# A change to a kernel

A Trainium2 kernel in raw Bass. Each change is traced through the code before it is run; then its result is given, and at the end why.

## The inputs

From the reference program:

~~~python
kernel_name = 'mk_vit_tower_d2_tok_img768_r4_bd6747'
~~~

The reference program's inputs, by name, type and shape:

~~~text
x: float32 [16, 3, 96, 96]
L0_tok_ln_gamma: float32 [3840]
L0_tok_ln_beta: float32 [3840]
L0_tok_W: float32 [192, 3840]
L0_tok_b: float32 [192]
L0_attn_Wqkv: float32 [576, 192]
L0_attn_Wproj: float32 [192, 192]
L0_attn_bproj: float32 [192]
L0_attn_s_q: float32 []
L0_attn_s_k: float32 []
L0_attn_s_v: float32 []
L0_attn_s_attn: float32 []
L0_attn_s_after: float32 []
L0_ffn_router_w: float32 [192, 8]
L0_ffn_router_b: float32 [8]
L0_ffn_w1: float32 [8, 192, 512]
L0_ffn_w2: float32 [8, 192, 512]
L0_ffn_w3: float32 [8, 512, 192]
L1_attn_ln1_w: float32 [192]
L1_attn_ln1_b: float32 [192]
L1_attn_ln2_w: float32 [192]
L1_attn_ln2_b: float32 [192]
L1_attn_in_proj_w: float32 [902, 192]
L1_attn_conv_w: float32 [512, 4]
L1_attn_conv_b: float32 [512]
L1_attn_dt_bias: float32 [6]
L1_attn_A_log: float32 [6]
L1_attn_D_skip: float32 [6]
L1_attn_ssm_norm_w: float32 [384]
L1_attn_out_proj_w: float32 [192, 384]
L1_attn_fc1_w: float32 [768, 192]
L1_attn_fc2_w: float32 [192, 384]
L1_ffn_router_w: float32 [8, 192]
L1_ffn_Wg: float32 [8, 768, 192]
L1_ffn_Wu: float32 [8, 768, 192]
L1_ffn_Wd: float32 [8, 192, 768]
~~~

## The kernel

This version passes the check below. Parts that the changes do not touch are left out, as marked.

~~~python
from contextlib import ExitStack
import numpy as np
import concourse.bass as bass
from concourse import mybir
ALU = mybir.AluOpType
ACT = mybir.ActivationFunctionType
F32 = mybir.dt.float32
BF16 = mybir.dt.bfloat16
I32 = mybir.dt.int32
U32 = mybir.dt.uint32
AX = mybir.AxisListType
P = 128
IMGS, CH, SIDE, PATCH = 16, 3, 96, 16
GRID = SIDE // PATCH
NTOK = GRID * GRID
T = IMGS * NTOK
TT = (T + P - 1) // P
TPAD = TT * P
LAST = T - (TT - 1) * P
D, DH, DM = 192, 96, 2
HB = IMGS // 2 * NTOK
WIN = GRID + 1
NWIN = IMGS * WIN * WIN
NCH = CH * 2 * 4
NALL = NCH + CH * 2
RING = 12
KTOK = PATCH * PATCH * CH * 5
PAIRS = IMGS // 2
HEADS, HD = 12, 16
HH = HEADS // 2
QLO, QHI, AHI = -4.0, 3.0, 7.0
MAGIC = 12582912.0
EPS = 1e-5
E = 8
SSH, SSD, SSN = 6, 64, 64
DI = SSH * SSD
DC = 4
HP = DI // P
SEG = NTOK + DC - 1
M1_TILES = (T + E * (P - 1)) // P
M2_TILES = (2 * T + E * (P - 1)) // P
M1_H, M2_H = 512, 768
WARM_START, WARM_SCORES, WARM_SORTED, WARM_NORM = 8, 12, (7, 7), 14
WEFF = (3, 6, 9, 12)
TILE_BANK = (4, 5, 6, 7, 1)
SUMS = 8
DX = D + 2
ORDER = (TT - 1,) + tuple(range(TT - 1))
N_CONST = 42
W2 = 2 * HH * NTOK
SEGW = SSH * NTOK
def token_sums(eng, src, row, tot, step):
    w = src.rearrange("p y (r x) -> p (y r) x", x=WIN)
    step(eng.tensor_tensor(row[:].rearrange("p y r x -> p (y r) x"), w[:, :, 0:GRID], w[:, :, 1:WIN], ALU.add))
    r = row[:].rearrange("p y (b r) x -> p y b (r x)", r=WIN)
    t = tot[:, 0:T].rearrange("p (b n) -> p b n", n=NTOK)
    step(eng.tensor_tensor(t, r[:, 0, :, 0:NTOK], r[:, 0, :, GRID:GRID + NTOK], ALU.add))
    step(eng.tensor_tensor(t, t, r[:, 1, :, 0:NTOK], ALU.add))
    step(eng.tensor_tensor(t, t, r[:, 1, :, GRID:GRID + NTOK], ALU.add))
    for wy in range(2):
        for xh in range(2):
            half = slice(64 * xh, 64 * xh + 64)
            c = src[half, 1 - wy].rearrange("p (b r x) -> p b r x", r=WIN, x=WIN)
            c = c[:, :, wy:wy + GRID, 1 - xh:1 - xh + GRID]
            th = tot[half, 0:T].rearrange("p (b r x) -> p b r x", r=GRID, x=GRID)
            step(eng.tensor_tensor(th, th, c, ALU.add))
def build(nc, A, out):
    with ExitStack() as ctx:
        def sb(name, shape, dt=F32, scope=ctx):
            return scope.enter_context(nc.sbuf_tensor(name, shape, dt))
        ps = ctx.enter_context(nc.psum_tensor("ps", [P, 8, 512], F32))
        def row_of(b, n, parts=P):
            return ps[0:parts, b:b + n, :].rearrange("p b n -> p (b n)")
        def two_halves(b, parts=P):
            return ps[0:parts, b:b + 2, 0:HB]
        def scratch(name, rows, cols, dt):
            return nc.dram_tensor(name, (rows, cols), dt, kind="Internal").ap()
# ... lines 78 to 80 left out
        ident = sb("ident", [P, P])
# ... lines 82 to 97 left out
        neg_r = sb("neg_r", [P, P])
        tile_m = sb("tile_m", [P, M2_TILES])
        spare = sb("spare", [P, 2, M2_TILES])
        token_val = sb("token_val", [P, 2, TT, 4], BF16)
        ones8 = sb("ones8", [P, E])
        busy = sb("busy", [P, 512], BF16)
        wqkv = sb("wqkv", [DH, DM, 3 * D])
        wproj = sb("wproj", [DH, DM, D])
        bproj = sb("bproj", [P, D])
        scales = sb("scales", [P, 5])
        tok_b = sb("tok_b", [1, D])
        rw = [sb("rw1", [DH, DM, E]), sb("rw2", [DH, DM, E])]
        rb1 = sb("rb1", [P, E])
        inproj = sb("inproj", [DH, DM, 2 * DI + 2 * SSN + SSH])
        convw = sb("convw", [P, HP + 1, DC])
        convb = sb("convb", [P, HP + 1])
        dskip = sb("dskip", [P, HP])
        dtb = sb("dtb", [P, SSH])
        alog = sb("alog", [P, SSH])
        normw = sb("normw", [P, HP])
        outproj = sb("outproj", [P, HP, D])
        fc1 = sb("fc1", [DH, DM, 2 * DI])
        fc2 = sb("fc2", [P, HP, D])
        ln1 = sb("ln1", [DH, 2, DM])
        ln2 = sb("ln2", [DH, 2, DM])
        arena = ExitStack()
        xp = sb("xp", [P, RING, TPAD], scope=arena)
        arena.close()
        w12 = [sb(f"w12_{i}", [DH, DM, 2 * M2_H]) for i in range(2)]
        w3 = [sb(f"w3_{i}", [P, M2_H // P, D]) for i in range(2)]
        h = sb("h", [P, TT, D])
        hb = sb("hb", [P, TT, D])
        xn = sb("xn", [P, TT, D])
        xt = sb("xt", [DH, DM, TPAD])
        xtp = sb("xtp", [DH, DM, IMGS, 64])
        st6 = sb("st6", [P, TT, 6])
        mv = sb("mv", [P, TT, 2])
        std = sb("std", [P, TT])
        rstd = sb("rstd", [P, TT])
        std2 = sb("std2", [P, TT])
        rstd2 = sb("rstd2", [P, TT])
# ... lines 139 to 193 left out
        at = sb("at", [P, 2, 512], BF16, scope=arena)
# ... lines 195 to 234 left out
        S = {n: ctx.enter_context(nc.semaphore(n)) for n in """
# ... lines 236 to 248 left out
        MOE = (dict(n=M1_TILES, hid=M1_H, k=1, w12=A["m1_w12"], w3=A["m1_w3"], before=0),
               dict(n=M2_TILES, hid=M2_H, k=2, w12=A["m2_w12"], w3=A["m2_w3"], before=M1_TILES))
        for r in MOE:
            q = r["n"] // 4
            r["groups"] = [(0, 1), (1, q), (q, 2 * q), (2 * q, 3 * q), (3 * q, 4 * q)]
            r["group_of"] = [i for i, (lo, hi) in enumerate(r["groups"]) for _ in range(lo, hi)]
        N_ATT, N_SSM, N_FIRST = 16 * 7, 16 * 13, 14
        block = ctx.enter_context(nc.Block())
        @block.sync
        def _(sp):
            def load(dst, src, s):
                sp.dma_start(dst, src).then_inc(S[s], 16)
            load(gam[:], A["gam"], "d_gam")
            load(bet[:], A["bet"], "d_gam")
# ... lines 263 to 265 left out
                load(wall[:, k, :], A["w_sh"][:, k, :], ("d_w0", "d_w0b")[yh])
                load(xw[:, 0, yh], A["xw"][:, 0, yh], ("d_x0", "d_x0b")[yh])
            load(wall[:, NCH + 2:NALL, :], A["w_un"][:, 2:, :], "d_wub")
            for c in range(1, CH):
                load(wall[:, 8 * c:8 * c + 8, :], A["w_sh"][:, 8 * c:8 * c + 8, :], f"d_w{c}")
                load(xw[:, c], A["xw"][:, c], f"d_x{c}")
            for dst, name in ((wqkv, "wqkv"), (wproj, "wproj"), (bproj, "bproj"), (scales, "scales"),
                              (tok_b, "tok_b"), (rw[0], "rw1"), (rb1, "rb1")):
                load(dst[:], A[name], "d_att")
            for dst, name in ((rw[1], "rw2"), (inproj, "inproj"), (convw, "convw"), (convb, "convb"),
                              (dskip, "dskip"), (dtb, "dtb"), (alog, "alog"), (normw, "normw"),
                              (outproj, "outproj"), (fc1, "fc1"), (fc2, "fc2"), (ln1, "ln1"), (ln2, "ln2")):
                load(dst[:], A[name], "d_ssm")
            def experts_io(m):
                r = MOE[m]
                n, hid, before = r["n"], r["hid"], r["before"]
                def expert(j):
                    return sp.value_load(te[0:1, bass.ds(j, 1)], min_val=0, max_val=E - 1)
                def up_weights(e, b):
                    sp.dma_start(w12[b][:, :, 0:2 * hid],
                                 r["w12"][bass.ds(e, 1)].rearrange("e p m n -> (e p) m n")).then_inc(d_w12[b], 16)
                def down_weights(e, b):
                    sp.dma_start(w3[b][:, 0:hid // P, :],
                                 r["w3"][bass.ds(e, 1)].rearrange("e p c n -> (e p) c n")).then_inc(d_w3[b], 16)
                sp.wait_ge(S["v_xn"], TT * (2 if m == 0 else 6))
                load(token_x[m].rearrange("(t p) d -> p t d", p=P), xn[:], "d_tx")
                sp.wait_ge(S["v_te"], m + 1)
                e = expert(0)
                up_weights(e, 0)
                sp.wait_ge(S["d_xg0"], 16 * (m + 1))
                down_weights(e, 0)
                e = expert(1)
                up_weights(e, 1)
                down_weights(e, 1)
                with sp.Fori(1, n // 2) as i:
                    for b in range(2):
                        e = expert(i * 2 + b)
                        sp.wait_ge(S["p_gu"], i * 4 + (2 * b - 2 + 2 * before))
                        up_weights(e, b)
                        sp.wait_ge(S["p_y"], i * 2 + (b - 1 + before))
                        down_weights(e, b)
                for b in range(2):
                    sp.wait_ge(d_y[b], 8 * (n + before))
                for k in range(r["k"]):
                    y = token_y[m][k * TPAD:(k + 1) * TPAD, :].rearrange("(t p) d -> p t d", p=P)
                    s = ("d_yg", "d_yg2")[k]
                    load(yg[m][:, k, 0:TT - 1, :], y[:, 0:TT - 1], s)
                    load(yg[m][0:LAST, k, TT - 1, :], y[0:LAST, TT - 1], s)
# ... lines 314 to 324 left out
            def const(ins):
                made[0] += 1
                ins.then_inc(S["g_const"], 1)
                pool.wait_ge(S["g_const"], made[0])
# ... lines 329 to 348 left out
            def step(ins):
                n_sq[0] += 1
                ins.then_inc(S["g_sq"], 1)
                pool.wait_ge(S["g_sq"], n_sq[0])
# ... lines 353 to 384 left out
            def iota(out, pattern, base=0, channel_multiplier=0):
                const(g.iota(out, pattern=pattern, base=base, channel_multiplier=channel_multiplier,
                             allow_small_or_imprecise_dtypes=True))
# ... lines 388 to 410 left out
            def experts_io(m):
                r = MOE[m]
                n, before = r["n"], r["before"]
                pool.wait_ge(S["v_src"], m + 1)
                pool.wait_ge(S["d_tx"], 16 * (m + 1))
                for j in range(n):
                    g.indirect_dma_start(
                        xg[:, j, :], None, token_x[m],
                        bass.IndirectOffsetOnAxis(ap=src_id[:, j:j + 1], axis=0))\
                        .then_inc(S[f"d_xg{r['group_of'][j]}"], 16)
                pool.wait_ge(S["v_id"], m + 1)
                for j in range(n):
                    pool.wait_ge(S["a_y"], j + 1 + before)
                    g.indirect_dma_start(
                        token_y[m], bass.IndirectOffsetOnAxis(ap=row_id[:, j:j + 1], axis=0),
                        ysb[m][:, j % 2, :], None).then_inc(d_y[j % 2], 16)
# ... lines 427 to 450 left out
        def _(act):
            a = nc.scalar
            for c in range(CH):
                act.wait_ge(S[f"d_x{c}"], 16)
                for k in range(8):
# ... lines 456 to 468 left out
                    act.wait_ge(S["d_gam"], 32)
                    act.wait_ge(S["v_weff"], WEFF[n // 4 if n < 8 else c + 1] - 2)
                    a.activation(wall[:, n, :], wall[:, n, :], ACT.Copy, scale=bet[:, n:n + 1])\
                        .then_inc(S["a_beta"], 1)
# ... lines 473 to 480 left out
            for i, t in enumerate(ORDER):
# ... lines 482 to 485 left out
                a.activation(std[:, t:t + 1], mv[:, t, 1:2], ACT.Sqrt, bias=eps_t[:]).then_inc(S["a_std"], 1)
            def deviations(i, twice=False):
                for t in range(TT):
                    act.wait_ge(S["v_mv"], TT * (i - 1) + t + 1)
                    a.activation(std[:, t:t + 1], mv[:, t, 1:2], ACT.Sqrt,
                                 bias=eps2_t[:] if twice else eps_t[:], scale=1.0 + EPS if twice else 1.0)\
                        .then_inc(S["a_std"], 1)
            def transposed(i, padded=False, ln=None):
                act.wait_ge(S["p_tr"], 2 * i - 1)
                act.wait_ge(S["g_pad"], 2)
                src = row_of(0, 2, DH)[:, 0:T]
                dst = xt[:, 0, 0:T]
                if padded:
                    src = src.rearrange("p (b n) -> p b n", n=NTOK)
                    dst = xtp[:, 0, :, 0:NTOK]
                if ln is None:
                    a.copy(dst, src).then_inc(S["a_xt"], 1)
                else:
                    act.wait_ge(S["d_ssm"], N_SSM)
                    a.activation(dst, src, ACT.Identity, bias=ln[:, 1, 0:1],
                                 scale=ln[:, 0, 0:1]).then_inc(S["a_xt"], 1)
            transposed(1, padded=True)
            act.wait_ge(S["v_cs"], 3)
            for r in range(4):
                if r == 2:
                    act.wait_ge(S["p_v"], 1)
                    a.activation(vf[:].rearrange("p (b j) d -> p b (j d)", j=2), ps[:, 0:4, 0:2 * D], ACT.Identity,
                                 bias=magic_t[:], scale=rsc[:, 2:3]).then_inc(S["a_vf"], 1)
                act.wait_ge(S["p_qk"], r + 1)
                a.activation(qf[:, r, :].rearrange("p (b n) -> p b n", b=2), two_halves(4 + 2 * (r % 2), DH),
                             ACT.Identity,
                             bias=magic_t[0:DH, :], scale=rsc[0:DH, r // 2:r // 2 + 1]).then_inc(S["a_qf"], 1)
            act.wait_ge(S["g_pad"], 6)
            for j in range(PAIRS):
# ... lines 520 to 540 left out
                def gathered(i):
                    lo, hi = r["groups"][i]
                    act.wait_ge(S["p_gt"], 10 * m + 2 * i + 1)
                    a.copy(xgt[:, 0, lo * P:hi * P], ps[0:DH, 6, 0:(hi - lo) * P]).then_inc(S["a_gt"], 1)
                def silu(j, s):
                    act.wait_ge(S["p_gu"], j * 2 + (s + 1 + 2 * before))
                    a.activation(sg[:, s, 0:half], ps[:, 2 * s, 0:half], ACT.Silu).then_inc(S["a_sg"], 1)
                def result(j, b, stored=None):
                    act.wait_ge(S["p_y"], j + (1 + before))
                    if stored is not None:
                        act.wait_ge(d_y[b], stored * 16 + 8 * before)
                    a.copy(ysb[m][:, b, :], ps[:, 4 + b, 0:D]).then_inc(S["a_y"], 1)
# ... lines 553 to 629 left out
        def _(dve):
            v = nc.vector
            chain = [0]
            def link(ins):
                chain[0] += 1
                ins.then_inc(S["v_c"], 1)
                dve.wait_ge(S["v_c"], chain[0])
# ... lines 637 to 678 left out
            def moments(i, t):
                dve.wait_ge(S["p_ht"], i + 1)
                if i == 0:
                    dve.wait_ge(S["a_s1"], 1)
                link(v.tensor_scalar(negmu[:, t:t + 1], ps[:, TILE_BANK[t], D:D + 1], -1.0 / KTOK, None, ALU.mult))
                link(v.scalar_tensor_tensor(out=var[:, t:t + 1], in0=negmu[:, t:t + 1], scalar=negmu[:, t:t + 1],
                                            in1=mom[:, t:t + 1], op0=ALU.mult, op1=ALU.subtract))
                v.tensor_scalar(nvar[:, t:t + 1], var[:, t:t + 1], 0.0, None, ALU.min).then_inc(S["v_var"], 1)
# ... lines 687 to 700 left out
            def normalised_first(i, t):
                dve.wait_ge(S["a_std"], i + 1)
                v.reciprocal(rstd[:, t:t + 1], std[:, t:t + 1]).then_inc(S["v_rs"], 1)
                dve.wait_ge(S["v_rs"], i + 1)
                v.tensor_scalar(xn[:, t, :], h[:, t, :], mv[:, t, 0:1], rstd[:, t:t + 1],
                                ALU.subtract, ALU.mult).then_inc(S["v_xn"], 1)
            def statistics(i, t, src, between=None):
                v.bn_stats(st6[:, t, :], src[:, t, :]).then_inc(S["v_bn"], 1)
                if between is not None:
                    between()
                dve.wait_ge(S["v_bn"], TT * (i - 1) + t + 1)
                v.bn_aggr(mv[:, t, :], st6[:, t, :]).then_inc(S["v_mv"], 1)
            def layer_norm(i, tile, src, ready, base, stds, dst=xn):
                n_r = TT * (i - 1)
                def reciprocal(t):
                    dve.wait_ge(S["a_std"], stds + t + 1)
                    v.reciprocal(rstd[:, t:t + 1], std[:, t:t + 1]).then_inc(S["v_rs"], 1)
                def normalised(t):
                    dve.wait_ge(S["v_rs"], n_r + t + 1)
                    v.tensor_scalar(dst[:, t, :], src[:, t, :], mv[:, t, 0:1], rstd[:, t:t + 1],
                                    ALU.subtract, ALU.mult).then_inc(S["v_xn"], 1)
# ... lines 722 to 726 left out
                    statistics(i, t, src, None if t == 0 else lambda: normalised(t - 1))
                reciprocal(TT - 1)
                normalised(TT - 1)
            def transposed(i, padded=False, ln=None):
                dve.wait_ge(S["p_tr"], 2 * i)
                dve.wait_ge(S["g_pad"], 2)
                src = row_of(2, 2, DH)[:, 0:T]
                dst = xt[:, 1, 0:T]
                if padded:
                    src = src.rearrange("p (b n) -> p b n", n=NTOK)
                    dst = xtp[:, 1, :, 0:NTOK]
                if ln is None:
                    v.tensor_copy(dst, src).then_inc(S["v_xt"], 1)
                else:
                    dve.wait_ge(S["d_ssm"], N_SSM)
                    v.tensor_scalar(dst, src, ln[:, 0, 1:2], ln[:, 1, 1:2], ALU.mult, ALU.add)\
                        .then_inc(S["v_xt"], 1)
# ... lines 744 to 749 left out
            transposed(1, padded=True)
            v.reciprocal(rsc[:], scales[:]).then_inc(S["v_cs"], 1)
            link(v.tensor_tensor(c_sc[:, 2:3], scales[:, 0:1], scales[:, 1:2], ALU.mult))
            v.tensor_scalar(c_sc[:, 0:1], c_sc[:, 2:3], float(HD) ** -0.5 / NTOK, None, ALU.mult)\
# ... lines 754 to 758 left out
            for m in range(DM):
                dve.wait_ge(S["a_qf"], m + 1)
                link(v.tensor_scalar(qi[:, m, :], qf[:, m, :], MAGIC, QLO, ALU.subtract, ALU.max))
                for hh in range(HH):
                    v.tensor_scalar(qe[:, m, :, hh, :], qi[:, m, :].rearrange("p (b n) -> p b n", n=NTOK),
                                    QHI, head_mask[:, hh:hh + 1], ALU.min, ALU.mult).then_inc(S["v_qe"], 1)
            dve.wait_ge(S["a_vf"], 1)
            link(v.tensor_scalar(vc[:], vf[:], MAGIC, QLO, ALU.subtract, ALU.max))
# ... lines 767 to 796 left out
            def attended(t):
                dve.wait_ge(S["p_proj"], t + 1)
                v.scalar_tensor_tensor(out=h[:, t, :], in0=ps[:, TILE_BANK[t], 0:D], scalar=scales[:, 4:5],
                                       in1=hb[:, t, :], op0=ALU.mult, op1=ALU.add).then_inc(S["v_h"], 1)
# ... lines 801 to 884 left out
                def gathered(i):
                    lo, hi = r["groups"][i]
                    dve.wait_ge(S["p_gt"], 10 * m + 2 * i + 2)
                    v.tensor_copy(xgt[:, 1, lo * P:hi * P], ps[0:DH, 7, 0:(hi - lo) * P])\
                        .then_inc(S["v_gt"], 1)
                def product(j, s):
                    dve.wait_ge(S["a_sg"], j * 2 + (s + 1 + 2 * before))
                    v.tensor_tensor(ht[:, s, 0:half], sg[:, s, 0:half], ps[:, 2 * s + 1, 0:half], ALU.mult)\
                        .then_inc(S["v_ht"], 1)
# ... lines 894 to 906 left out
            def routed(t):
                rows = P if t < TT - 1 else LAST
                dve.wait_ge(S["d_yg"], 32)
                v.scalar_tensor_tensor(out=h[0:rows, t, :], in0=yg[0][0:rows, 0, t, :],
                                       scalar=gate[0:rows, 0, t:t + 1], in1=h[0:rows, t, :],
                                       op0=ALU.mult, op1=ALU.add).then_inc(S["v_h"], 1)
# ... lines 913 to 989 left out
            def scanned(t):
                dve.wait_ge(S["p_out"], t + 1)
                v.scalar_tensor_tensor(out=x2[:, t, :], in0=ps[:, TILE_BANK[t], 0:D],
                                       scalar=rstd2[:, t:t + 1], in1=xn[:, t, :], op0=ALU.mult, op1=ALU.add)\
                    .then_inc(S["v_x2"], 1)
# ... lines 995 to 1002 left out
            def fed_forward(t):
                dve.wait_ge(S["p_f2"], t + 1)
                v.tensor_tensor(h[:, t, :], ps[:, TILE_BANK[t], 0:D], hb[:, t, :], ALU.add)\
                    .then_inc(S["v_h"], 1)
# ... lines 1007 to 1017 left out
        def _(pe):
            mm = nc.tensor.matmul
            def keep_busy(bank, n):
                for _ in range(n):
                    mm(ps[:, bank, :], busy[:, 0:P], busy[:], start=True, stop=True)
            pe.wait_ge(S["g_const"], N_FIRST)
            keep_busy(0, WARM_START)
            def chunk(n, t):
                return mm(ps[:, TILE_BANK[t], 0:D + 1], xp[:, n % RING, t * P:t * P + P], weff[:, n, 0:D + 1],
                          start=(n == 0), stop=(n == NCH - 1))
# ... lines 1028 to 1050 left out
                    mm(ps[:, 3, D:2 * D], ones[:], acc[:, 0, :], start=True, stop=True)\
                        .then_inc(S["p_st"], 1)
            def transposes(i, src, count, order=tuple(range(TT))):
                for at_, t in enumerate(order):
                    pe.wait_ge(S["v_xn"], count + at_ + 1)
                    for m in range(DM):
                        ins = nc.tensor.transpose(row_of(2 * m, 2, DH)[:, t * P:t * P + P],
                                                  src[:, t, m * DH:m * DH + DH], ident[:])
                        if t == order[-1]:
                            ins.then_inc(S["p_tr"], 1)
                    if order[0] == 0:
                        keep_busy(TILE_BANK[t % 4], 2)
                    elif t == order[2]:
                        keep_busy(TILE_BANK[order[1]], 2)
                    elif t == order[3]:
                        keep_busy(TILE_BANK[order[2]], 3)
                pe.wait_ge(S["a_xt"], i)
                pe.wait_ge(S["v_xt"], i)
            def windows(m, b):
                return xtp[:, m, 8 * b:8 * b + 8, 0:NTOK]
            transposes(1, xn, 0, ORDER)
            pe.wait_ge(S["d_att"], N_ATT)
            for r in range(4):
                if r == 2:
                    for j in range(PAIRS):
                        for m in range(DM):
                            ins = mm(ps[:, j // 2, (j % 2) * D:(j % 2 + 1) * D],
                                     xtp[:, m, 2 * j:2 * j + 2, :].rearrange("p i n -> p (i n)"),
                                     wqkv[:, m, 2 * D:3 * D], start=(m == 0), stop=(m == 1))
                    ins.then_inc(S["p_v"], 1)
                if r >= 2:
                    pe.wait_ge(S["a_qf"], r - 1)
                for m in range(DM):
                    for b in range(2):
                        ins = mm(ps[0:DH, 4 + 2 * (r % 2) + b, 0:HB], wqkv[:, m, DH * r:DH * r + DH], windows(m, b),
                                 start=(m == 0), stop=(m == 1))
                ins.then_inc(S["p_qk"], 1)
            def scores(j):
                if j == 0:
                    pe.wait_ge(S["a_vf"], 1)
                    keep_busy(0, WARM_SCORES)
                    pe.wait_ge(S["v_qe"], 2 * HH)
                    pe.wait_ge(S["v_ki"], 2)
                    pe.wait_ge(S["a_qf"], 4)
                if j >= 3:
                    pe.wait_ge(S["v_pre"], j - 2)
                for i in range(2):
                    for m in range(DM):
                        ins = mm(ps[64 * i:64 * i + 64, 4 + j % 3, m * HH * NTOK:(m + 1) * HH * NTOK],
                                 ki[:, m, 2 * j + i, :],
                                 qe[:, m, 2 * j + i].rearrange("p h n -> p (h n)"), start=True, stop=True)
                ins.then_inc(S["p_sc"], 1)
            def attend(j):
                if j == 0:
                    pe.wait_ge(S["v_vi"], 2)
                pe.wait_ge(S["a_at"], j + 1)
                for i in range(2):
                    for hh in range(HEADS):
                        ins = mm(ps[64 * i:64 * i + 64, j // 2, (j % 2) * D + hh * HD:(j % 2) * D + (hh + 1) * HD],
                                 at[:, j % 2, hh * NTOK:hh * NTOK + 64], vi[:, i, j, hh * HD:(hh + 1) * HD],
                                 start=True, stop=True)
                ins.then_inc(S["p_av"], 1)
# ... lines 1113 to 1135 left out
            def experts(m_):
                r = MOE[m_]
                n, hid, before = r["n"], r["hid"], r["before"]
                tiles = hid // P // 2
                transposes(2 if m_ == 0 else 5, xn, TT if m_ == 0 else 5 * TT)
                for t in range(TT):
                    for m in range(DM):
                        ins = mm(ps[:, 6, t * E:t * E + E], xt[:, m, t * P:t * P + P], rw[m_][:, m, :],
                                 start=(m == 0), stop=(m == 1))
                ins.then_inc(S["p_lg"], 1)
                pe.wait_ge(S["v_oh"], m_ + 1)
                for t in range(TT):
                    for u in range(t):
                        mm(ps[:, 7, t * E:t * E + E], onesb[:], ohb[:, u, :], start=(u == 0), stop=False)
# ... lines 1150 to 1154 left out
                ins.then_inc(S["p_rk"], 1)
                pe.wait_ge(S["v_inv"], m_ + 1)
                for i in range(r["k"] * TT):
                    k = P if i % TT < TT - 1 else LAST
# ... lines 1159 to 1161 left out
                def gathered(i):
                    lo, hi = r["groups"][i]
                    lo1, hi1 = MOE[0]["groups"][i]
                    pe.wait_ge(S[f"d_xg{i}"], 16 * (hi - lo + m_ * (hi1 - lo1)))
                    if i >= 1:
                        pe.wait_ge(S["a_gt"], 5 * m_ + i)
                        pe.wait_ge(S["v_gt"], 5 * m_ + i)
                    for m in range(DM):
                        for c in range(hi - lo):
                            ins = nc.tensor.transpose(ps[0:DH, 6 + m, c * P:c * P + P],
                                                      xg[:, lo + c, m * DH:m * DH + DH], ident[:])
                        ins.then_inc(S["p_gt"], 1)
                pe.wait_ge(S["v_src"], m_ + 1)
                keep_busy(0, WARM_SORTED[m_])
                gathered(0)
                pe.wait_ge(S["a_gt"], 5 * m_ + 1)
                pe.wait_ge(S["v_gt"], 5 * m_ + 1)
                def up(j, b, s, wait=True):
                    if s == 0:
                        pe.wait_ge(d_w12[b], (j + (2 - b)) * 8 + 8 * before)
                    if wait:
                        pe.wait_ge(S["v_ht"], j * 2 + (s - 1 + 2 * before))
                    for g in range(2):
                        for c in range(tiles):
                            col = g * hid + (s * tiles + c) * P
                            for m in range(DM):
                                ins = mm(ps[:, 2 * s + g, c * P:c * P + P], w12[b][:, m, col:col + P],
                                         xgt[:, m, bass.ds(j * P, P)], start=(m == 0), stop=(m == 1))
                    ins.then_inc(S["p_gu"], 1)
                def down(j, b, s, wait=True):
                    pe.wait_ge(S["v_ht"], j * 2 + (s + 1 + 2 * before))
                    if s == 0:
                        pe.wait_ge(d_w3[b], (j + (2 - b)) * 8 + 8 * before)
                    if s == 0 and wait:
                        pe.wait_ge(S["a_y"], j + (before - 1))
                    for c in range(tiles):
                        ins = mm(ps[:, 4 + b, 0:D], ht[:, s, c * P:c * P + P], w3[b][:, s * tiles + c, :],
                                 start=(s == 0 and c == 0), stop=(s == 1 and c == tiles - 1))
                    if s == 1:
                        ins.then_inc(S["p_y"], 1)
                up(0, 0, 0, wait=False)
                up(0, 0, 1, wait=False)
                gathered(1)
                down(0, 0, 0, wait=False)
                for j in (1, 2):
                    if j == 1:
                        pe.wait_ge(S["a_gt"], 5 * m_ + 2)
                        pe.wait_ge(S["v_gt"], 5 * m_ + 2)
                    up(j, j % 2, 0)
                    if j == 2:
# ... lines 1212 to 1215 left out
                    down(j, j % 2, 0, wait=(j == 2))
                pe.wait_ge(S["a_gt"], 5 * m_ + 5)
                pe.wait_ge(S["v_gt"], 5 * m_ + 5)
                with pe.Fori(2, n // 2) as i:
                    for b in (1, 0):
# ... lines 1221 to 1228 left out
                down(n - 1, 1, 0)
                down(n - 1, 1, 1)
            experts(0)
            pe.wait_ge(S["v_h"], 2 * TT + 1)
            keep_busy(0, WARM_NORM)
            transposes(3, xn2, 2 * TT)
            for m in range(DM):
                for b in range(2):
                    ins = mm(ps[0:SSH, 6 + b, 0:HB], inproj[:, m, 2 * DI + 2 * SSN:], windows(m, b),
                             start=(m == 0), stop=(m == 1))
            ins.then_inc(S["p_dt"], 1)
            cols = (2 * DI, DI, DI + P, DI + 2 * P, 0, P, 2 * P)
            for s, c0 in enumerate(cols):
                if s == 1:
                    pe.wait_ge(S["a_dtr"], 1)
                    for j in range(PAIRS):
                        ins = nc.tensor.transpose(ps[:, 4, j * SSH:j * SSH + SSH],
                                                  dtr[:, 2 * j:2 * j + 2, :].rearrange("p i n -> p (i n)"),
                                                  ident[0:SSH, 0:SSH])
                    ins.then_inc(S["p_dt"], 1)
                if s == 2:
                    pe.wait_ge(S["v_u"], 2)
                if s >= 4:
                    pe.wait_ge(S["a_cp"], 2 * (s - 3))
                for m in range(DM):
                    for b in range(2):
                        ins = mm(ps[:, 2 * (s % 4) + b, 0:HB], inproj[:, m, c0:c0 + P], windows(m, b),
                                 start=(m == 0), stop=(m == 1))
                ins.then_inc(S["p_in"], 1)
            pe.wait_ge(S["g_av"], 1)
            pe.wait_ge(S["a_z"], 2)
            for j in range(PAIRS):
                ins = mm(ps[:, j // 2, (j % 2) * SEGW:(j % 2 + 1) * SEGW], later_blk[:],
                         av[:, j].rearrange("p h n -> p (h n)"), start=True, stop=True)
                if j % 2 == 1:
                    ins.then_inc(S["p_seg"], 1)
            pe.wait_ge(S["a_cp"], 8)
            pe.wait_ge(S["a_xs"], 2)
            for b in range(IMGS):
# ... lines 1268 to 1272 left out
            def token_major(j):
                if j == 1:
                    pe.wait_ge(S["v_gm"], 1)
                if j >= 2:
                    pe.wait_ge(S["v_dtx"], j - 1)
                for r in range(HP):
                    ins = nc.tensor.transpose(ps[:, 6 + j % 2, r * P:r * P + P],
                                              xst[:, r, 2 * j:2 * j + 2, :].rearrange("p i n -> p (i n)"),
                                              ident[:])
                ins.then_inc(S["p_xs"], 1)
            def scan(j):
# ... lines 1284 to 1286 left out
                pe.wait_ge(S["v_dtx"], j + 1)
                pe.wait_ge(S["v_mix" if j % 2 == 0 else "g_mix"], j // 2 + 1)
                for hh in range(SSH):
                    o = 64 * (hh % 2)
# ... lines 1291 to 1317 left out
                for r in range(HP):
                    ins = mm(ps[:, TILE_BANK[t], 0:D], yt[:, r, t * P:t * P + P], outproj[:, r, :],
                             start=(r == 0), stop=(r == HP - 1))
                ins.then_inc(S["p_out"], 1)
            pe.wait_ge(S["a_std"], 3 * TT + 2)
            transposes(4, xn, 4 * TT)
            for r in range(HP):
                if r == 2:
                    pe.wait_ge(S["v_fc"], 1)
                for g in range(2):
                    for m in range(DM):
                        for b in range(2):
                            ins = mm(ps[:, 4 * (r % 2) + 2 * g + b, 0:HB],
                                     fc1[:, m, g * DI + r * P:g * DI + r * P + P],
                                     xt[:, m, HB * b:HB * b + HB], start=(m == 0), stop=(m == 1))
                    ins.then_inc(S["p_fc"], 1)
            pe.wait_ge(S["v_fc"], HP)
            for t in range(TT):
                for r in range(HP):
                    ins = mm(ps[:, TILE_BANK[t], 0:D], ft[:, r, t * P:t * P + P],
                             fc2[:, r, :], start=(r == 0), stop=(r == HP - 1))
                ins.then_inc(S["p_f2"], 1)
            experts(1)
def _halves(w):
    return w.reshape(DM, DH, -1).transpose(1, 0, 2)
def _chunks(w):
    return w.reshape(-1, P, w.shape[-1]).transpose(1, 0, 2)
def _patch_rows(w):
    n = w.shape[0]
    w = w.reshape(n, 2, 8, 2, 8, 5, CH)
    sh = np.stack([w[..., s, :] for s in (1, 3, 4, 2)])
    sh = sh.transpose(4, 3, 5, 6, 2, 0, 1)
    sh = sh.reshape(P, NCH, n)
    un = w[..., 0, :]
    un = un[:, ::-1, :, ::-1]
    un = un.transpose(3, 2, 4, 5, 1, 0).reshape(P, CH * 2, n)
    return sh, un
def _rows(w):
    return np.broadcast_to(w.reshape(1, -1), (P, w.size))
def kernel(**inputs):
# ... lines 1358 to 1364 left out
    for name, src in (("gam", "L0_tok_ln_gamma"), ("bet", "L0_tok_ln_beta")):
# ... lines 1366 to 1381 left out
    L = "L1_attn_"
# ... lines 1383 to 1396 left out
    for name, arr in a.items():
        arrays["in_" + name] = np.ascontiguousarray(arr)
        aps[name] = nc.dram_tensor("in_" + name, arr.shape, mybir.dt.from_np(arr.dtype),
                                   kind="ExternalInput").ap()
    out = nc.dram_tensor("out_h", (T, D), F32, kind="ExternalOutput").ap()
# ... lines 1402 to 1405 left out
~~~

## The check

Each version is built for the chip and then run in the instruction-level simulator with its race detector on. The run must end, and the outputs must be finite and agree with the reference within bounds. A version can fail by a data race, a semaphore race, a deadlock, NaN or inf, wrong values, a read of memory that it has not written, or a refusal by the build. The simulator fills memory that was never written with NaN and refuses most reads of bytes that still belong to an earlier tile.

## Change 1, to the kernel above

~~~diff
--- before.py
+++ after.py
@@ -40,6 +40,7 @@
 M1_TILES = (T + E * (P - 1)) // P
 M2_TILES = (2 * T + E * (P - 1)) // P
 M1_H, M2_H = 512, 768
+REM = D - P
 WARM_START, WARM_SCORES, WARM_SORTED, WARM_NORM = 8, 12, (7, 7), 14
 WEFF = (3, 6, 9, 12)
 TILE_BANK = (4, 5, 6, 7, 1)
@@ -49,6 +50,13 @@
 N_CONST = 42
 W2 = 2 * HH * NTOK
 SEGW = SSH * NTOK
+SPLITS = ((0, P, slice(REM, P)), (REM, D, slice(0, REM)))
+Q_RUNS = ((0, 0, DH), (1, DH, 2 * DH), (0, 2 * DH, 3 * DH), (1, 3 * DH, 4 * DH))
+V_RUNS = ((0, 2 * D, 3 * D),)
+IN_RUNS = ((0, 0, 2 * P), (1, 2 * P, DI), (0, DI, DI + P), (1, DI + P, 2 * DI + P), (0, 2 * DI + P, 2 * DI + P + SSH))
+FC_RUNS = ((0, 0, DI), (1, DI, 2 * DI))
+RW_RUNS = ((0, 0, E),)
+IN_PAIRS = ((2 * DI + P, 2 * DI), (DI, DI + P), (0, DI + 2 * P), (P, 2 * P))
 def token_sums(eng, src, row, tot, step):
     w = src.rearrange("p y (r x) -> p (y r) x", x=WIN)
     step(eng.tensor_tensor(row[:].rearrange("p y r x -> p (y r) x"), w[:, :, 0:GRID], w[:, :, 1:WIN], ALU.add))
@@ -101,14 +109,15 @@
         token_val = sb("token_val", [P, 2, TT, 4], BF16)
         ones8 = sb("ones8", [P, E])
         busy = sb("busy", [P, 512], BF16)
-        wqkv = sb("wqkv", [DH, DM, 3 * D])
+        wqkv = sb("wqkv", [P, 2, 3 * D])
+        wv2 = sb("wv2", [P, 2, D])
         wproj = sb("wproj", [DH, DM, D])
         bproj = sb("bproj", [P, D])
         scales = sb("scales", [P, 5])
         tok_b = sb("tok_b", [1, D])
-        rw = [sb("rw1", [DH, DM, E]), sb("rw2", [DH, DM, E])]
+        rw = [sb("rw1", [P, 2, E]), sb("rw2", [P, 2, E])]
         rb1 = sb("rb1", [P, E])
-        inproj = sb("inproj", [DH, DM, 2 * DI + 2 * SSN + SSH])
+        inproj = sb("inproj", [P, 2, 2 * DI + 2 * SSN + SSH])
         convw = sb("convw", [P, HP + 1, DC])
         convb = sb("convb", [P, HP + 1])
         dskip = sb("dskip", [P, HP])
@@ -116,10 +125,10 @@
         alog = sb("alog", [P, SSH])
         normw = sb("normw", [P, HP])
         outproj = sb("outproj", [P, HP, D])
-        fc1 = sb("fc1", [DH, DM, 2 * DI])
+        fc1 = sb("fc1", [P, 2, 2 * DI])
         fc2 = sb("fc2", [P, HP, D])
-        ln1 = sb("ln1", [DH, 2, DM])
-        ln2 = sb("ln2", [DH, 2, DM])
+        ln1 = sb("ln1", [P, 2, 2])
+        ln2 = sb("ln2", [P, 2, 2])
         arena = ExitStack()
         xp = sb("xp", [P, RING, TPAD], scope=arena)
         arena.close()
@@ -128,8 +137,8 @@
         h = sb("h", [P, TT, D])
         hb = sb("hb", [P, TT, D])
         xn = sb("xn", [P, TT, D])
-        xt = sb("xt", [DH, DM, TPAD])
-        xtp = sb("xtp", [DH, DM, IMGS, 64])
+        xt = sb("xt", [P, 2, TPAD])
+        xtp = sb("xtp", [P, 2, IMGS, 64])
         st6 = sb("st6", [P, TT, 6])
         mv = sb("mv", [P, TT, 2])
         std = sb("std", [P, TT])
@@ -252,7 +261,7 @@
             q = r["n"] // 4
             r["groups"] = [(0, 1), (1, q), (q, 2 * q), (2 * q, 3 * q), (3 * q, 4 * q)]
             r["group_of"] = [i for i, (lo, hi) in enumerate(r["groups"]) for _ in range(lo, hi)]
-        N_ATT, N_SSM, N_FIRST = 16 * 7, 16 * 13, 14
+        N_ATT, N_SSM, N_FIRST = 16 * 26, 16 * 40, 14
         block = ctx.enter_context(nc.Block())
         @block.sync
         def _(sp):
@@ -269,12 +278,39 @@
             for c in range(1, CH):
                 load(wall[:, 8 * c:8 * c + 8, :], A["w_sh"][:, 8 * c:8 * c + 8, :], f"d_w{c}")
                 load(xw[:, c], A["xw"][:, c], f"d_x{c}")
-            for dst, name in ((wqkv, "wqkv"), (wproj, "wproj"), (bproj, "bproj"), (scales, "scales"),
-                              (tok_b, "tok_b"), (rw[0], "rw1"), (rb1, "rb1")):
+            def rows_of(dst, name, lo, hi, cols, at, s):
+                src = A[name]
+                while lo < hi:
+                    m, p = divmod(lo, DH)
+                    n = min(hi - lo, DH - p)
+                    load(dst[at:at + n, cols[0]:cols[1]], src[p:p + n, m, cols[2]:cols[3]], s)
+                    lo, at = lo + n, at + n
+            def split(dst, name, runs, s, shift=0):
+                for v, c0, c1 in runs:
+                    lo, hi, part = SPLITS[v]
+                    cols = (c0 - shift, c1 - shift, c0, c1)
+                    rows_of(dst[:, 0], name, lo, hi, cols, 0, s)
+                    rows_of(dst[:, 1], name, (hi, 0)[v], (D, lo)[v], cols, part.start, s)
+            split(wqkv, "wqkv", Q_RUNS + V_RUNS, "d_att")
+            split(wv2, "wqkv", ((1, 2 * D, 3 * D),), "d_att", shift=2 * D)
+            split(rw[0], "rw1", RW_RUNS, "d_att")
+            for dst, name in ((wproj, "wproj"), (bproj, "bproj"), (scales, "scales"), (tok_b, "tok_b"), (rb1, "rb1")):
                 load(dst[:], A[name], "d_att")
-            for dst, name in ((rw[1], "rw2"), (inproj, "inproj"), (convw, "convw"), (convb, "convb"),
-                              (dskip, "dskip"), (dtb, "dtb"), (alog, "alog"), (normw, "normw"),
-                              (outproj, "outproj"), (fc1, "fc1"), (fc2, "fc2"), (ln1, "ln1"), (ln2, "ln2")):
+            split(rw[1], "rw2", RW_RUNS, "d_ssm")
+            split(inproj, "inproj", IN_RUNS, "d_ssm")
+            split(fc1, "fc1", FC_RUNS, "d_ssm")
+            for dst, name in ((ln1, "ln1"), (ln2, "ln2")):
+                for v in range(2):
+                    lo, hi, _ = SPLITS[v]
+                    at = 0
+                    while lo < hi:
+                        m, p = divmod(lo, DH)
+                        n = min(hi - lo, DH - p)
+                        sp.dma_start(dst[at:at + n, :, v], A[name][p:p + n, :, m],
+                                     allow_slow_non_contiguous=True).then_inc(S["d_ssm"], 16)
+                        lo, at = lo + n, at + n
+            for dst, name in ((convw, "convw"), (convb, "convb"), (dskip, "dskip"), (dtb, "dtb"), (alog, "alog"),
+                              (normw, "normw"), (outproj, "outproj"), (fc2, "fc2")):
                 load(dst[:], A[name], "d_ssm")
             def experts_io(m):
                 r = MOE[m]
@@ -493,7 +529,7 @@
             def transposed(i, padded=False, ln=None):
                 act.wait_ge(S["p_tr"], 2 * i - 1)
                 act.wait_ge(S["g_pad"], 2)
-                src = row_of(0, 2, DH)[:, 0:T]
+                src = row_of(0, 2)[:, 0:T]
                 dst = xt[:, 0, 0:T]
                 if padded:
                     src = src.rearrange("p (b n) -> p b n", n=NTOK)
@@ -730,7 +766,7 @@
             def transposed(i, padded=False, ln=None):
                 dve.wait_ge(S["p_tr"], 2 * i)
                 dve.wait_ge(S["g_pad"], 2)
-                src = row_of(2, 2, DH)[:, 0:T]
+                src = row_of(2, 2)[:, 0:T]
                 dst = xt[:, 1, 0:T]
                 if padded:
                     src = src.rearrange("p (b n) -> p b n", n=NTOK)
@@ -1054,8 +1090,8 @@
                 for at_, t in enumerate(order):
                     pe.wait_ge(S["v_xn"], count + at_ + 1)
                     for m in range(DM):
-                        ins = nc.tensor.transpose(row_of(2 * m, 2, DH)[:, t * P:t * P + P],
-                                                  src[:, t, m * DH:m * DH + DH], ident[:])
+                        ins = nc.tensor.transpose(row_of(2 * m, 2)[:, t * P:t * P + P],
+                                                  src[:, t, REM * m:REM * m + P], ident[:])
                         if t == order[-1]:
                             ins.then_inc(S["p_tr"], 1)
                     if order[0] == 0:
@@ -1066,25 +1102,42 @@
                         keep_busy(TILE_BANK[order[2]], 3)
                 pe.wait_ge(S["a_xt"], i)
                 pe.wait_ge(S["v_xt"], i)
-            def windows(m, b):
-                return xtp[:, m, 8 * b:8 * b + 8, 0:NTOK]
+            def windows(m, b, rows=slice(0, P)):
+                return xtp[rows, m, 8 * b:8 * b + 8, 0:NTOK]
+            def paired(outs, w, cols, moving):
+                for v in range(2):
+                    c0, c1 = cols[v]
+                    for b in range(2):
+                        mm(outs[v][b], w[:, 0, c0:c1], moving(v, b), start=True, stop=False)
+                for b in range(2):
+                    done = []
+                    for v in range(2):
+                        c0, c1 = cols[v]
+                        rows = SPLITS[v][2]
+                        done.append(mm(outs[v][b], w[rows, 1, c0:c1], moving(1 - v, b, rows), start=False, stop=True))
+                return done
             transposes(1, xn, 0, ORDER)
             pe.wait_ge(S["d_att"], N_ATT)
-            for r in range(4):
+            for r in (0, 2):
                 if r == 2:
-                    for j in range(PAIRS):
-                        for m in range(DM):
-                            ins = mm(ps[:, j // 2, (j % 2) * D:(j % 2 + 1) * D],
-                                     xtp[:, m, 2 * j:2 * j + 2, :].rearrange("p i n -> p (i n)"),
-                                     wqkv[:, m, 2 * D:3 * D], start=(m == 0), stop=(m == 1))
+                    wv = (wqkv[:, :, 2 * D:3 * D], wv2)
+                    tokens = [xtp[:, m].rearrange("p i n -> p (i n)") for m in range(2)]
+                    for q in range(2):
+                        for j in range(4 * q, 4 * q + 4):
+                            v = j // 2 % 2
+                            mm(ps[:, j // 2, (j % 2) * D:(j % 2 + 1) * D], tokens[v][:, j * P:j * P + P],
+                               wv[v][:, 0, :], start=(j % 2 == 0), stop=False)
+                        for i in range(2):
+                            for v in range(2):
+                                j = 4 * q + 2 * v + i
+                                rows = SPLITS[v][2]
+                                ins = mm(ps[:, j // 2, (j % 2) * D:(j % 2 + 1) * D], tokens[1 - v][rows, j * P:j * P + P],
+                                         wv[v][rows, 1, :], start=False, stop=(i == 1))
                     ins.then_inc(S["p_v"], 1)
-                if r >= 2:
-                    pe.wait_ge(S["a_qf"], r - 1)
-                for m in range(DM):
-                    for b in range(2):
-                        ins = mm(ps[0:DH, 4 + 2 * (r % 2) + b, 0:HB], wqkv[:, m, DH * r:DH * r + DH], windows(m, b),
-                                 start=(m == 0), stop=(m == 1))
-                ins.then_inc(S["p_qk"], 1)
+                    pe.wait_ge(S["a_qf"], 2)
+                outs = [[ps[0:DH, 4 + 2 * v + b, 0:HB] for b in range(2)] for v in range(2)]
+                for ins in paired(outs, wqkv, [(DH * (r + v), DH * (r + v) + DH) for v in range(2)], windows):
+                    ins.then_inc(S["p_qk"], 1)
             def scores(j):
                 if j == 0:
                     pe.wait_ge(S["a_vf"], 1)
@@ -1140,7 +1193,8 @@
                 transposes(2 if m_ == 0 else 5, xn, TT if m_ == 0 else 5 * TT)
                 for t in range(TT):
                     for m in range(DM):
-                        ins = mm(ps[:, 6, t * E:t * E + E], xt[:, m, t * P:t * P + P], rw[m_][:, m, :],
+                        rows = slice(0, P) if m == 0 else SPLITS[0][2]
+                        ins = mm(ps[:, 6, t * E:t * E + E], xt[rows, m, t * P:t * P + P], rw[m_][rows, m, :],
                                  start=(m == 0), stop=(m == 1))
                 ins.then_inc(S["p_lg"], 1)
                 pe.wait_ge(S["v_oh"], m_ + 1)
@@ -1232,29 +1286,28 @@
             pe.wait_ge(S["v_h"], 2 * TT + 1)
             keep_busy(0, WARM_NORM)
             transposes(3, xn2, 2 * TT)
-            for m in range(DM):
-                for b in range(2):
-                    ins = mm(ps[0:SSH, 6 + b, 0:HB], inproj[:, m, 2 * DI + 2 * SSN:], windows(m, b),
-                             start=(m == 0), stop=(m == 1))
-            ins.then_inc(S["p_dt"], 1)
-            cols = (2 * DI, DI, DI + P, DI + 2 * P, 0, P, 2 * P)
-            for s, c0 in enumerate(cols):
-                if s == 1:
+            for i, pair in enumerate(IN_PAIRS):
+                if i == 1:
                     pe.wait_ge(S["a_dtr"], 1)
                     for j in range(PAIRS):
                         ins = nc.tensor.transpose(ps[:, 4, j * SSH:j * SSH + SSH],
                                                   dtr[:, 2 * j:2 * j + 2, :].rearrange("p i n -> p (i n)"),
                                                   ident[0:SSH, 0:SSH])
                     ins.then_inc(S["p_dt"], 1)
-                if s == 2:
                     pe.wait_ge(S["v_u"], 2)
-                if s >= 4:
-                    pe.wait_ge(S["a_cp"], 2 * (s - 3))
-                for m in range(DM):
-                    for b in range(2):
-                        ins = mm(ps[:, 2 * (s % 4) + b, 0:HB], inproj[:, m, c0:c0 + P], windows(m, b),
-                                 start=(m == 0), stop=(m == 1))
-                ins.then_inc(S["p_in"], 1)
+                if i == 2:
+                    pe.wait_ge(S["a_cp"], 2)
+                if i == 3:
+                    pe.wait_ge(S["a_cp"], 6)
+                wide = [SSH if i == 0 else P, P]
+                banks = ((6, 0), (2, 4), (0, 6), (2, 4))[i]
+                outs = [[ps[0:wide[v], banks[v] + b, 0:HB] for b in range(2)] for v in range(2)]
+                done = paired(outs, inproj, [(pair[v], pair[v] + wide[v]) for v in range(2)], windows)
+                if i == 2:
+                    done[1].then_inc(S["p_in"], 2)
+                else:
+                    done[0].then_inc(S["p_dt" if i == 0 else "p_in"], 1)
+                    done[1].then_inc(S["p_in"], 1)
             pe.wait_ge(S["g_av"], 1)
             pe.wait_ge(S["a_z"], 2)
             for j in range(PAIRS):
@@ -1321,15 +1374,13 @@
                 ins.then_inc(S["p_out"], 1)
             pe.wait_ge(S["a_std"], 3 * TT + 2)
             transposes(4, xn, 4 * TT)
+            def halves(m, b, rows=slice(0, P)):
+                return xt[rows, m, HB * b:HB * b + HB]
             for r in range(HP):
                 if r == 2:
                     pe.wait_ge(S["v_fc"], 1)
-                for g in range(2):
-                    for m in range(DM):
-                        for b in range(2):
-                            ins = mm(ps[:, 4 * (r % 2) + 2 * g + b, 0:HB],
-                                     fc1[:, m, g * DI + r * P:g * DI + r * P + P],
-                                     xt[:, m, HB * b:HB * b + HB], start=(m == 0), stop=(m == 1))
+                outs = [[ps[:, 4 * (r % 2) + 2 * g + b, 0:HB] for b in range(2)] for g in range(2)]
+                for ins in paired(outs, fc1, [(g * DI + r * P, g * DI + r * P + P) for g in range(2)], halves):
                     ins.then_inc(S["p_fc"], 1)
             pe.wait_ge(S["v_fc"], HP)
             for t in range(TT):
~~~

### Trace

1. Hunks in diff order.
- Constants: `REM = 64`, `SPLITS`, the `*_RUNS` and `IN_PAIRS`.
- Buffers: `wqkv`, `rw`, `inproj`, `fc1`, `ln1`, `ln2`, `xt` and `xtp` go from 96 to 128 partitions; `wv2` is new.
- `N_ATT = 16*26`, `N_SSM = 16*40`.
- SP loads: `rows_of`, `split` and a loop for ln1/ln2, on `d_att` and `d_ssm`.
- ACT and DVE `transposed`: PSUM source widened to 128 partitions, banks 0-1 and 2-3.
- PE `transposes`: column windows 0:128 and 64:192.
- PE `paired`: q/k in banks 4-7, V in banks 0-3, with `p_qk`, `p_v`, `a_qf`.
- PE router in bank 6.
- PE in-projection: reordered banks, `p_dt`, `p_in`, `a_cp`, `v_u`.
- PE fc1: banks 0-7, `p_fc`.

2. Does the split cover each of the 192 features once? `xt[:, 0]` holds features 0..127 and `xt[:, 1]` holds 64..191. For v=0 the main product takes slot 0 with weight rows 0..127. The remainder takes `moving(1, b, 64:128)`, features 128..191, with `w[64:128, 1]`. `rows_of` writes that slice from lo=128, hi=192, at=64. For v=1 the main product takes features 64..191, and the remainder takes `moving(0, b, 0:64)`, features 0..63, with weights loaded from lo=0, hi=64, at=0. Coverage is exact in both forms.

3. Does `rows_of` map onto the [96, 2, n] source? lo=0 gives m=0, p=0, n=96, then lo=96 gives m=1, p=0, n=32, at=96. lo=128 gives m=1, p=32, n=64. For v=1, lo=64 gives p=64, n=32, then m=1, n=96, at=32. The last run, lo=0 to 64, is one load. Every run costs three DMAs.

4. Semaphore totals. `d_att`: wqkv 5 runs = 15, wv2 3, rw1 3, five others, total 26. `d_ssm`: rw2 3, inproj 15, fc1 6, ln1 and ln2 4 each, eight others, total 3+15+6+8+8 = 40. Both constants agree. Each wait takes the full total, so no partial count is trusted.

5. Is any weight column read in the form not loaded? q/k columns 0:96 and 192:288 are form 0, 96:192 and 288:384 form 1; `Q_RUNS` agrees. V uses form 0 from `wqkv[:, :, 384:576]` and form 1 from `wv2`, loaded with shift 384 into 0:192. `IN_RUNS` are 0:256 v0, 256:384 v1, 384:512 v0, 512:896 v1, 896:902 v0. The pairs read (896:902, 768:896), (384, 512), (0, 640), (128, 256), each inside its form. fc1 uses form g for `g*384 + r*128`. The router uses form 0 and rows 64:128. The unwritten half of slot 1 is never read.

6. V in shared banks. q=0: j=0 starts bank 0 and clears its bits; j=1 has start False on columns 192:384 and overwrites cleared bits. j=2 and 3 do the same in bank 1. Remainders then add in the order j=0, 2, 1, 3, all with start False and bits set. q=1 repeats in banks 2 and 3. The Trainium skill's PSUM page names this idiom: one clearing matmul per bank, later groups on disjoint columns. The last write, j=7, carries `p_v`. Even j never gets stop, but odd j's remainder, the last write in each bank, does, and the page says the last flag has no effect on hardware.

7. Can two row tiles hit one bank at once? The Trainium skill says that writes of different row tiles of one tiling mode into one bank and quadrant at the same time raise a collision. In `paired`, remainders go v0 (rows 64:128) and v1 (rows 0:64), for b=0 then b=1, to four different banks. In V the disjoint row tiles alternate between banks 2q and 2q+1. Full-height matmuls overlap the rows of any remainder, as in the router's bank 6, where the rows 64:128 product sits between full-height ones. Within one `paired` call and within V no disjoint pair shares a bank; in-projection banks 0-1, written from rows 0:64 at i=0 and from rows 64:128 at i=2, have the `a_cp` 2 wait between.

8. q/k handshakes. r=0 fills banks 4-7; `done` is rebuilt for each b, so its entries are the b=1 matmuls, each after its own b=0. `p_qk` reaches 1 with banks 4-5 final while only bank 7 remains to be written, then 2. ACT raises `a_qf` to 2, and PE waits for 2 before r=2 rewrites 4-7. ACT's wait on `p_v` is met since V is issued earlier.

9. In-projection. i=0: dt in banks 6-7, B/C in 0-1; `p_dt`=1, `p_in`=1. i=1: waits `a_dtr` 1, transposes into bank 4, raises `p_dt` to 2, waits `v_u` 2, then writes 2-5; `p_in` 2 and 3. i=2: `a_cp` 2 covers banks 0-1, `a_dtr` covers 6-7. Column 640 must be signalled as 4 and column 0 as 5; one increment of 2 on the final matmul gives 5 only when both are final. i=3: `a_cp` 6 covers the copies of banks 2-5; `p_in` 6 and 7. Banks match the old s%4 map: 768→0, 384→2, 512→4, 640→6, 0→0, 128→2, 256→4.

10. Could the earlier `v_u` wait form a cycle? It now precedes `p_in` 2. The DVE lines that raise `v_u` are left out, as are the ACT lines around them. The old wait guarded bank 4, which holds the dt transposes signalled by `p_dt` 2, and that signal still comes first. Nothing printed makes `v_u` need `p_in` 2; some risk stays.

11. Is `then_inc(S["p_in"], 2)` legal? The Trainium skill's overview says that compute semaphores increment by 1. No printed line refuses a 2, and `then_inc` takes a value. `allow_slow_non_contiguous=True` is likewise a builder argument that no printed line tests. Both stay small build risks.

12. Widened copies. `transposes` writes 128 PSUM partitions for t=0..4, columns up to 640, crossing banks at t=4 exactly on 512. ACT and DVE copy 0:576 on 128 partitions; ln slices have 128 partitions, filled by two DMAs per v, with feature offset 64 for v=1. Pad columns of `xt` and `xtp` come from the `g_pad` writes, which are left out; their partition range cannot be read.

13. fc1: r=0 banks 0-3, r=1 banks 4-7, r=2 waits `v_fc` 1 and reuses 0-3. `p_fc` rises twice per r, each after its own g is final. `at = 0` in the SP body makes a local name that no SP line outside the ln1/ln2 loop reads. `wv2` adds 1536 bytes per partition; the total cannot be formed, and the growth is small.

14. Forecast: a pass. The riskiest new access is the V accumulation in shared banks, closed by `start=(j % 2 == 0)` and the remainders' `start=False`. The residual doubts are the moved `v_u` wait, the increment of 2 and the unseen pad writes.

Verdict before the run: it passes the check (chance of passing: 79 in 100).

### Result

The version passed the check. It also gave the right result on a Trainium2 chip.

## Why change 1 passed

A near version deadlocked:

~~~text
DeadlockException: Deadlock detected!
simulate(): machine quiescent with 33 timeline(s) still parked — deadlock:
  core 0 I-1574: parked on SemWait { wait: SyncWait { sync_type: semaphore, id: 217, ant_name: Some("p_gt"), wait_mode: sem_ge_imm, wait_value: Some(2), wait_reg: None }, receive_overhead_ns: 7 }
  core 0 I-2663: parked on SemWait { wait: SyncWait { sync_type: semaphore, id: 115, ant_name: Some("d_xg0"), wait_mode: sem_ge_imm, wait_value: Some(16), wait_reg: None }, receive_overhead_ns: 29 }
[cut]
~~~

From that version to this one:

~~~diff
--- before.py
+++ after.py
@@ -262,5 +262,5 @@
             r["groups"] = [(0, 1), (1, q), (q, 2 * q), (2 * q, 3 * q), (3 * q, 4 * q)]
             r["group_of"] = [i for i, (lo, hi) in enumerate(r["groups"]) for _ in range(lo, hi)]
-        N_ATT, N_SSM, N_FIRST = 16 * 26, 16 * 41, 14
+        N_ATT, N_SSM, N_FIRST = 16 * 26, 16 * 40, 14
         block = ctx.enter_context(nc.Block())
         @block.sync
~~~

The easiest place to break was the DMA count behind `act.wait_ge(S["d_ssm"], N_SSM)` and the matching DVE wait. Loads that were one DMA per tensor are now several, and the constant must equal what SP issues. In `d_ssm`, `rw2` has one run of 3, `inproj` five runs of 3 = 15, and `fc1` two of 3 = 6. `ln1` and `ln2` have 4 each, and eight plain loads follow. That is 3 + 15 + 6 + 8 + 8 = 40, so the semaphore ends at 640, which is `16 * 40`. `d_att` gives 15 + 3 + 3 + 5 = 26 in the same way.

The near version differs only in `16 * 41`. It waits for 656, which no load supplies, so an engine at that wait parks for ever. The printed message lines name `p_gt` at 2 and `d_xg0` at 16, in the first experts stage. The printed `N_SSM` waits sit under `ln`. Likely Pool, which issues the gathers that raise `d_xg0`, stands at a `d_ssm` wait in left-out or cut lines, and the `p_gt` wait follows from it.

The rule comes from the code: `wait_ge` is met only if the increments reach its value. The Trainium skill's DMA page adds that only the full count means all data landed, so a constant below the total would be unsafe too; that version was not run.

The trace in hindsight. The forecast was right. Step 4 decided it: it recounted 26 and 40 against both constants, the very count the near version gets wrong. The passing run and the chip result settle the open doubts of steps 10 and 11: the moved `v_u` wait forms no cycle, and the increment of 2 and `allow_slow_non_contiguous=True` are accepted. They also show the widened pads of step 12 did no harm. Steps 10 and 12 rested on left-out lines (`v_u`, `g_pad`), and step 13 left the space total unformed.

To carry over. When a change splits one DMA load into several on a shared semaphore, count every `dma_start` that its runs and row cuts produce and compare 16 times that count with each constant waited on; one too many is a wait that nothing meets.
